# A change to a kernel

A Trainium2 kernel in raw Bass. Each change is traced through the code before it is run; then its result is given, and at the end why.

## The inputs

From the reference program:

~~~python
kernel_name = 'mk_decoder_preln_d1_seqx_r8_63d117'
~~~

The reference program's inputs, by name, type and shape:

~~~text
x: float32 [4, 512, 128]
ctx_1024: float32 [4, 77, 128]
L0_attn_wq: float32 [1024, 128]
L0_attn_wk: float32 [1024, 128]
L0_attn_wv: float32 [1024, 128]
L0_attn_wo: float32 [128, 1024]
L0_xattn_Wq: float32 [128, 128]
L0_xattn_bq: float32 [128]
L0_xattn_Wk: float32 [128, 128]
L0_xattn_bk: float32 [128]
L0_xattn_Wv: float32 [128, 128]
L0_xattn_bv: float32 [128]
L0_xattn_Wo: float32 [128, 128]
L0_xattn_bo: float32 [128]
L0_xattn_raw_thresholds: float32 [16, 1, 1]
L0_ffn_router_w: float32 [8, 128]
L0_ffn_experts_bias: float32 [8]
L0_ffn_w1: float32 [8, 128, 256]
L0_ffn_w3: float32 [8, 128, 256]
L0_ffn_w2: float32 [8, 256, 128]
L0_ffn_sw1: float32 [1, 128, 256]
L0_ffn_sw3: float32 [1, 128, 256]
L0_ffn_sw2: float32 [1, 256, 128]
~~~

## The kernel

This version passes the check below. Parts that the changes do not touch are left out, as marked.

~~~python
from contextlib import ExitStack
import concourse.bass as bass
from concourse import mybir
# ... lines 4 to 9 stand in the diff
P = 128
# ... lines 11 to 16 stand in the diff
HG = 8
PT = HG * GT
PARTS = B * S // PT
KB = POS // P
STEPS = HG * KB
LAG_ST, LAG_DG, LAG_SM = 3, 8, 9
VL = DH + 2
XH, XD, XK = 16, 8, 77
XF = XH * XK
XC = (XF + P - 1) // P
XL = XF - (XC - 1) * P
E, HID = 8, 256
HC = (E + 1) * HID // P
def wait_for(eng, sem, count):
    if not (isinstance(count, int) and count <= 0):
        eng.wait_ge(sem, count)
class Chain:
    def __init__(self, eng, sem):
        self.eng, self.sem, self.count = eng, sem, 0
    def link(self, instruction):
        self.count += 1
        instruction.then_inc(self.sem, 1)
        return instruction
    def wait(self):
        self.eng.wait_ge(self.sem, self.count)
def statistics(dve, chain, x, stats, moments, rstd, work, root_wanted, root_ready):
    for t in range(NT):
        chain.link(dve.bn_stats(stats[:, t, :], x[:, t, :]))
    chain.wait()
    for t in range(NT):
        chain.link(dve.bn_aggr(moments[:, t, :], stats[:, t, :]))
    chain.wait()
    var = work[:, 0, :]
    dve.tensor_scalar(var, moments[:, :, 1], EPS, None, ALU.add).then_inc(root_wanted, 1)
    dve.wait_ge(root_ready, 1)
    chain.link(dve.reciprocal(rstd[:, 0, :], work[:, 2, :]))
    chain.wait()
    chain.link(dve.tensor_tensor(work[:, 1, :], rstd[:, 0, :], rstd[:, 0, :], ALU.mult))
    chain.wait()
    chain.link(dve.tensor_tensor(work[:, 1, :], work[:, 1, :], var, ALU.mult))
    chain.wait()
    chain.link(dve.tensor_scalar(work[:, 1, :], work[:, 1, :], -0.5, 1.5, ALU.mult, ALU.add))
    chain.wait()
    chain.link(dve.tensor_tensor(rstd[:, 1, :], rstd[:, 0, :], work[:, 1, :], ALU.mult))
    chain.wait()
def normalize(dve, chain, x, stats, moments, rstd, work, xn, root_wanted, root_ready, xn_ready):
    statistics(dve, chain, x, stats, moments, rstd, work, root_wanted, root_ready)
    for t in range(NT):
        last = dve.tensor_scalar(xn[:, t, :], x[:, t, :], moments[:, t, 0:1],
                                 rstd[:, 1, t:t + 1], ALU.subtract, ALU.mult)
    last.then_inc(xn_ready, 1)
def transpose_tokens(pe, xn, ident, banks, xn_ready, xnT_full, xnT_ready):
    pe.wait_ge(xn_ready, 1)
    for q in range(NT // 4):
        if q >= 2:
            pe.wait_ge(xnT_ready, q - 1)
        for i in range(4):
            last = pe.transpose(banks[:, q % 2, i * P:(i + 1) * P], xn[:, 4 * q + i, :], ident[:])
        last.then_inc(xnT_full, 1)
def round_tokens(act, banks, xnT_hi, xnT_full, xnT_hi_ready):
    for q in range(NT // 4):
        act.wait_ge(xnT_full, q + 1)
        act.activation(xnT_hi[:, q * 512:(q + 1) * 512], banks[:, q % 2, :], ACT.Copy).then_inc(xnT_hi_ready, 1)
def token_rests(dve, banks, xnT_hi, xnT_lo, xnT_hi_ready, xnT_ready):
    for q in range(NT // 4):
        cols = slice(q * 512, (q + 1) * 512)
        dve.wait_ge(xnT_hi_ready, q + 1)
        dve.tensor_tensor(xnT_lo[:, cols], banks[:, q % 2, :], xnT_hi[:, cols].bitcast(F32),
                          ALU.subtract).then_inc(xnT_ready, 1)
# ... lines 86 to 93 left out
def self_attention(nc, sb, psum, sem, t):
# ... lines 95 to 106 left out
    p_hi, p_lo = sb("p_hi", [P, 4, POS], F32R), sb("p_lo", [P, 4, POS], F32R)
# ... lines 108 to 117 left out
    ident = t["ident"]
    w_raw = attn[:].rearrange("p a b -> p (a b)").rearrange("p (w c d) -> p w c d", w=2, c=C)
    sc = psum("scores", [P, 2, POS], F32)
    st = psum("scoresT", [P, 2, POS], F32)
    ov = psum("out_and_sum", [P, 2, POS], F32)
# ... lines 123 to 132 left out
    st_full, p_hi_ready, p_lo_ready = sem("st_full"), sem("p_hi_ready"), sem("p_lo_ready")
    ov_full, div_step, inv_ready, attn_ready = sem("ov_full"), sem("div_step"), sem("inv_ready"), sem("attn_ready")
    wo_full = sem("wo_full")
    def freed(job, part):
        kind, i = job
# ... lines 138 to 150 left out
    with nc.Block() as block:
        @block.sync
        def _(sp):
# ... lines 154 to 161 left out
        def _(pool):
# ... lines 163 to 184 left out
        def _(act):
# ... lines 186 to 191 left out
            def evacuate(job, slot, bank, part):
                kind, i = job
# ... lines 194 to 231 left out
        def _(dve):
# ... lines 233 to 235 left out
            def tokens(target):
                for i in range(PT // P):
                    tile = bass.ds(target * (PT // P) + i, 1)
                    last = dve.tensor_scalar(xn[:, i, :], x[:, tile, :].rearrange("p o d -> p (o d)"),
# ... lines 240 to 251 left out
            def rest(job, slot, bank, part):
                kind, i = job
                half = pj[:, bank, :].rearrange("p (w g t) -> p w g t", w=2, g=HG)
# ... lines 255 to 297 left out
            def steps(part, slot, has_before, has_next):
                jobs = jobs_of(has_before, has_next)
# ... lines 300 to 322 left out
        def _(pe):
            pe.wait_ge(w_loaded, 48)
            def project(job, target, bank, free, part):
                kind, i = job
                if free is not None:
                    wait_for(pe, *free)
                if kind == "xt":
                    pe.wait_ge(xn_ready, target + 1)
                    last = pe.transpose(pj[:, bank, 0:P], xn[:, i, :], ident[:])
                elif kind == "qk":
# ... lines 333 to 335 left out
                    for w in range(2):
                        out = pj[:, bank, w * PT:(w + 1) * PT]
                        hi = w_hi[:, w, i].rearrange("p o d -> p (o d)")
                        lo = w_lo[:, w, i].rearrange("p o d -> p (o d)")
                        pe.matmul(out, hi, xT_hi[:], start=True, stop=False)
                        pe.matmul(out, hi, xT_lo[:], start=False, stop=False)
                        last = pe.matmul(out, lo, xT_hi[:], start=False, stop=True)
                elif kind == "v":
# ... lines 344 to 346 left out
                    for e in range(2):
                        gl = 2 * i + e
                        for j in range(4):
                            last = pe.matmul(pj[GT * j:GT * j + GT, bank, e * 256:(e + 1) * 256],
                                             x_part[:, gl * GT:(gl + 1) * GT], wv[:, :, j, :], start=True, stop=True)
                else:
                    pe.wait_ge(attn_ready, (target + 1) * HG)
                    for c in range(C // 2):
                        last = pe.matmul(pj[:, bank, 0:D], attn[:, c, i * P:(i + 1) * P], woT[:, c, :],
                                         start=(c == 0), stop=(c == C // 2 - 1))
                    last.then_inc(wo_full, 1)
                    return
                last.then_inc(job_full, 1)
# ... lines 360 to 365 left out
            def weighted(m, ml, g):
                b, gl = ml % KB, ml // KB % HG
                pe.wait_ge(p_hi_ready, m + 1)
                if b == 0:
                    wait_for(pe, attn_ready, g - 1)
                hi = v_hi[:, gl, b].rearrange("p o d -> p (o d)")
                pe.matmul(ov[:, gl % 2, :], hi, p_hi[:, ml % 4, :], start=(b == 0), stop=False)
                pe.matmul(ov[0:VL, gl % 2, :], v_lo[:, gl, b], p_hi[:, ml % 4, :], start=False, stop=False)
                pe.wait_ge(p_lo_ready, m + 1)
                last = pe.matmul(ov[:, gl % 2, :], hi, p_lo[:, ml % 4, :], start=False, stop=(b == KB - 1))
                if b == KB - 1:
                    last.then_inc(ov_full, 1)
            def scores_t_of(part, k, slot):
# ... lines 379 to 382 left out
                keys = flat(1)[:, b * P:(b + 1) * P]
                out = st[:, k % 2, :]
                wait_for(pe, p_hi_ready, part * STEPS + k - 1)
# ... lines 386 to 391 left out
            def steps(part, slot, has_before, has_next):
                jobs = jobs_of(has_before, has_next)
                order = list(jobs)
                for k in range(STEPS):
# ... lines 396 to 405 left out
                    if k in jobs:
# ... lines 407 to 410 left out
                        project(jobs[k], target, n % 2, free, part)
            pe.wait_ge(wv_loaded, 32)
            for n, job in enumerate(FIRST_JOBS):
                project(job, 0, n % 2, freed(FIRST_JOBS[n - 2], -1) if n >= 2 else None, -1)
            pe.wait_ge(qk_ready, C)
            pe.wait_ge(ones_ready, 3)
            for m in range(LAG_SM):
                scores(m, m, 0)
            for m in range(LAG_ST):
                scores_t_of(0, m, 0)
# ... lines 421 to 428 stand in the diff
    plan, reader = [], {}
    for round_ in range(-1, B + 1):
        for kind, i, banks in PREP:
            batch = round_ - 1 if kind == "wo" else round_ + 1
            if 0 <= batch < B:
                needs = max([reader[b] + 1 for b in banks if b in reader], default=0)
                for b in banks:
                    reader[b] = len(plan)
                plan.append((kind, i, batch, banks, needs, round_))
    return plan
PLAN = prepare_plan()
def rows_of(j):
    return P if j < XC - 1 else XL
def cross_attention(nc, sb, psum, sem, t):
    x, ident = t["x"], t["ident"]
    xn = sb("xn2", [P, NT, D], F32)
    xnT_hi, xnT_lo = sb("xnT2_hi", [P, B * S], F32R), sb("xnT2_lo", [P, B * S], F32R)
    stats, moments = sb("stats2", [P, NT, 6], F32), sb("moments2", [P, NT, 2], F32)
    rstd, work = sb("rstd2", [P, 2, NT], F32), sb("work2", [P, 3, NT], F32)
    wqT, wkT, wvT, woT = (sb(f"x{n}", [P, D], F32) for n in ("wqT", "wkT", "wvT", "woT"))
    wq_hi, wq_lo = sb("xwq_hi", [P, D], F32R), sb("xwq_lo", [P, D], F32R)
    bias = sb("xbias", [P, 3], F32)
    bo = sb("bo", [P, D], F32)
    ctxT = sb("ctxT", [P, B, XK], F32)
# ... lines 453 to 470 stand in the diff
    pb = psum("prepare", [P, 3, S], F32)
    ov, z = psum("out2", [P, S], F32), psum("sum2", [P, S], F32)
    w_in, c_in, h_in, rep_in = sem("xw_loaded"), sem("ctx_loaded"), sem("heads_loaded"), sem("rep_loaded")
    root_wanted, root_ready, dve_chain = sem("root_wanted2"), sem("root_ready2"), sem("dve_chain2")
    xn_ready, xnT_full, xnT_hi_ready, xnT_ready = sem("xn_ready2"), sem("xnT_full2"), sem("xnT_hi_ready2"), sem("xnT_ready2")
    w_hi_ready, w_ready, head_row_ready = sem("xw_hi_ready"), sem("xw_ready"), sem("head_row_ready")
    sum_ready, first_full, k_ready, k_hi_ready, k_split = sem("sum_ready"), sem("first_full"), sem("k_ready"), sem("k_hi_ready"), sem("k_split")
# ... lines 478 to 488 stand in the diff
        @block.sync
        def _(sp):
            for dst, src in ((wqT, "xwqT_in"), (wkT, "xwkT_in"), (wvT, "xwvT_in"), (woT, "xwoT_in"), (bias, "xbias_in")):
                sp.dma_start(dst[:], t[src]).then_inc(w_in, 16)
            sp.dma_start(ctxT[:], t["ctxT_in"]).then_inc(c_in, 16)
            sp.dma_start(thr[:, 0:1], t["thr_in"]).then_inc(c_in, 16)
            sp.dma_start(head_row[:], t["head_row_in"]).then_inc(h_in, 16)
            sp.dma_start(head_col[:], t["head_col_in"]).then_inc(h_in, 16)
            sp.dma_start(bo[:], t["bo_in"].partition_broadcast(P)).then_inc(h_in, 16)
            sp.dma_start(own_head[:], t["own_head_in"]).then_inc(h_in, 16)
# ... lines 499 to 504 stand in the diff
                w, half = part // 2, slice(8 * (part % 2), 8 * (part % 2) + 8)
                src, dst = ((k_hi, keys_hi), (k_lo, keys_lo))[w]
                pool.tensor_tensor(dst[:, b % 2, half, :],
                                   src[:, b, :].bitcast(F32).rearrange("p (o k) -> p o k", o=1).broadcast_to([P, 8, XK]),
                                   head_col[:, half].rearrange("p (h o) -> p h o", o=1).broadcast_to([P, 8, XK]),
                                   ALU.mult).then_inc(keys_ready, 1)
            pool.wait_ge(h_in, 64)
            pool.wait_ge(k_split, 1)
            for part in range(4):
                keys(0, part)
# ... lines 515 to 528 stand in the diff
            act.activation(thr[:, 3:4], thr[:, 2:3], ACT.Exp).then_inc(thr_step, 1)
            act.wait_ge(thr_step, 1)
            act.activation(thr[:, 4:5], thr[:, 3:4], ACT.Ln, bias=1.0).then_inc(thr_step, 1)
            act.wait_ge(root_wanted, 1)
            act.activation(work[:, 2, :], work[:, 0, :], ACT.Sqrt).then_inc(root_ready, 1)
            act.wait_ge(w_in, 80)
            act.activation(wq_hi[:], wqT[:], ACT.Copy).then_inc(w_hi_ready, 1)
            act.wait_ge(h_in, 64)
            act.activation(head_row_r[:], head_row[:], ACT.Copy).then_inc(head_row_ready, 1)
            act.wait_ge(k_ready, 1)
            act.activation(k_hi[:], k_all[:], ACT.Copy).then_inc(k_hi_ready, 1)
            act.wait_ge(setup_read, 1)
            round_tokens(act, pb, xnT_hi, xnT_full, xnT_hi_ready)
# ... lines 542 to 560 stand in the diff
            dve.wait_ge(c_in, 32)
            chain.link(dve.tensor_scalar(thr[:, 1:2], thr[:, 0:1], -1.0, None, ALU.mult))
            dve.tensor_reduce(ctx_sum[:], ctxT[:], AX.X, ALU.add).then_inc(sum_ready, 1)
            chain.wait()
# ... lines 565 to 569 left out
            chain.link(dve.tensor_tensor(thr[:, 1:2], thr[:, 4:5], thr[:, 5:6], ALU.add))
            chain.wait()
            dve.tensor_scalar(thr[:, 0:1], thr[:, 1:2], XD ** 0.5, None, ALU.mult).then_inc(thr_done, 1)
            dve.wait_ge(first_full, 1)
            dve.wait_ge(w_in, 80)
            dve.tensor_scalar(k_all[:].rearrange("p b k -> p (b k)"), pb[:, 0, 0:B * XK], bias[:, 1:2], None,
                              ALU.add).then_inc(k_ready, 1)
            dve.tensor_copy(v_sum[:], pb[:, 1, 0:B])
            dve.wait_ge(w_hi_ready, 1)
            dve.tensor_tensor(wq_lo[:], wqT[:], wq_hi[:].bitcast(F32), ALU.subtract).then_inc(w_ready, 1)
            dve.wait_ge(k_ready, 1)
            dve.wait_ge(k_hi_ready, 1)
            dve.tensor_tensor(k_lo[:], k_all[:], k_hi[:].bitcast(F32), ALU.subtract).then_inc(k_split, 1)
            dve.wait_ge(thr_full, 1)
            dve.tensor_copy(thr_col[:, 0:XC - 1], pb[:, 2, 0:XC - 1])
            dve.tensor_copy(thr_col[0:XL, XC - 1:XC], pb[0:XL, 2, XC - 1:XC]).then_inc(setup_read, 1)
            dve.wait_ge(setup_read, 1)
            token_rests(dve, pb, xnT_hi, xnT_lo, xnT_hi_ready, xnT_ready)
            def read(n, kind, i, b, banks):
                dve.wait_ge(prep_full, n + 1)
                if kind == "q":
                    dve.wait_ge(q_hi_ready, b + 1)
# ... lines 592 to 605 stand in the diff
                        last = dve.tensor_reduce(neg_max[:, i, heads], pb[:, c, 0:w].rearrange("p (h k) -> p h k", k=XK),
                                                 AX.X, ALU.max, negate=True)
                elif kind == "turn":
                    last = dve.tensor_copy(neg_maxT[:, b % 2, :], pb[0:XH, 0, :])
                else:
                    if b == 0:
                        dve.wait_ge(bo_added, 1)
# ... lines 613 to 650 stand in the diff
            pe.wait_ge(c_in, 32)
            pe.wait_ge(h_in, 64)
            pe.wait_ge(sum_ready, 1)
            pe.matmul(pb[:, 0, 0:B * XK], wkT[:], ctxT[:].rearrange("p b k -> p (b k)"), start=True, stop=True)
            pe.matmul(pb[:, 1, 0:B], wvT[:], ctx_sum[:], start=True, stop=True).then_inc(first_full, 1)
            pe.wait_ge(thr_done, 3)
            for j in range(XC):
                r = rows_of(j)
                last = pe.matmul(pb[0:r, 2, j:j + 1], head_row[:, j * P:j * P + r], thr[:, 0:1], start=True, stop=True)
            last.then_inc(thr_full, 1)
            pe.wait_ge(setup_read, 1)
            transpose_tokens(pe, xn, ident, pb, xn_ready, xnT_full, xnT_ready)
            def prepare(n, kind, i, b, banks, needs):
                wait_for(pe, prep_read, needs)
                if kind == "q":
                    if b == 0:
                        pe.wait_ge(w_ready, 1)
                    at = slice(b * S, (b + 1) * S)
                    pe.matmul(pb[:, 0, :], wq_hi[:], xnT_hi[:, at], start=True, stop=False)
                    pe.matmul(pb[:, 0, :], wq_hi[:], xnT_lo[:, at], start=False, stop=False)
                    last = pe.matmul(pb[:, 0, :], wq_lo[:], xnT_hi[:, at], start=False, stop=True)
                elif kind == "v":
                    if i == 0:
                        pe.wait_ge(rep_in, 64)
                    for c, j in enumerate(V_CHUNKS[i]):
                        r = rows_of(j)
                        last = pe.matmul(pb[0:r, banks[0], c * D:(c + 1) * D], ctx_rep[:, b, j * P:j * P + r], wvT[:],
                                         start=True, stop=True)
                elif kind == "max":
                    if i == 0:
                        pe.wait_ge(q_hi_ready, b + 1)
                        pe.wait_ge(keys_ready, 4 * b + 4)
                    for c, heads in enumerate(cuts):
                        w = (heads.stop - heads.start) * XK
                        last = pe.matmul(pb[:, c, 0:w], q_hi[:, b % 2, i * P:(i + 1) * P],
                                         keys_hi[:, b % 2, heads, :].rearrange("p h k -> p (h k)"), start=True, stop=True)
                elif kind == "turn":
                    pe.wait_ge(prep_read, index["max", 3, b] + 1)
                    for i in range(4):
                        last = pe.transpose(pb[0:XH, 0, i * P:(i + 1) * P], neg_max[:, i, :], ident[:])
                else:
                    pe.wait_ge(outT_ready, b + 1)
                    for i in range(4):
                        last = pe.matmul(pb[:, banks[0], i * D:(i + 1) * D], out_T[:, i * P:(i + 1) * P], woT[:],
                                         start=True, stop=True)
                last.then_inc(prep_full, 1)
            flat = lambda a, b: a[:, b % 2].rearrange("p h k -> p (h k)")
# ... lines 698 to 704 stand in the diff
                pe.matmul(out, flat(keys_hi, b)[:, cut], q_hi[:, b % 2, :], start=True, stop=False)
                pe.matmul(out, flat(keys_hi, b)[:, cut], q_lo[:, b % 2, :], start=False, stop=False)
# ... lines 707 to 751 stand in the diff
    hit, cw = sb("hit", [P, 2, NT, E], F32), sb("cw", [P, NT, E], F32)
# ... lines 753 to 759 stand in the diff
    logits_full, gap_ready, gap_e_ready, cw_ready = sem("logits_full"), sem("gap_ready"), sem("gap_e_ready"), sem("cw_ready")
    gu_full, gate_ready, hidden_ready = sem("gu_full"), sem("gate_ready"), sem("hidden_ready")
    y_full, y_added, stored = sem("y_full"), sem("y_added"), sem("stored")
    NE = E + 1
# ... lines 764 to 794 stand in the diff
                for c in range(HC):
                    n = b * HC + c
                    act.wait_ge(gu_full, n + 1)
                    act.activation(gate[:, c % 3, :], g[:, c % 3, :], ACT.Silu).then_inc(gate_ready, 1)
        @block.vector
        def _(dve):
            chain = Chain(dve, dve_chain)
            normalize(dve, chain, x, stats, moments, rstd, work, xn, root_wanted, root_ready, xn_ready)
# ... lines 803 to 811 stand in the diff
            chain.link(dve.tensor_tensor(logits[:], y[:, 0, 0:NT * E].rearrange("p (t e) -> p t e", e=E),
                                         row(route_bias[:]), ALU.add))
            chain.wait()
            for i in range(NT):
                chain.link(dve.max(top[:, i, :], logits[:, i, :]))
            chain.wait()
            dve.tensor_tensor(gap[:], top[:, :, 1], top[:, :, 0], ALU.subtract).then_inc(gap_ready, 1)
            for i in range(NT):
                chain.link(dve.max_index(place[:, i, :], top[:, i, :], logits[:, i, :]))
            chain.wait()
# ... lines 822 to 824 left out
            chain.wait()
            chain.link(dve.reciprocal(weight[:, 0, :], gap_e[:, 1, :]))
            chain.wait()
# ... lines 828 to 830 left out
            chain.wait()
            for i in range(2):
                chain.link(dve.tensor_tensor(hit[:, i], hit[:, i], col(weight[:, i, :]), ALU.mult))
            chain.wait()
            dve.tensor_tensor(cw[:], hit[:, 0], hit[:, 1], ALU.add).then_inc(cw_ready, 1)
            dve.wait_ge(cw_ready, 1)
            with dve.Fori(0, B) as b:
                def add(e):
                    dve.wait_ge(y_full, b * NE + e + 1)
                    tiles = bass.ds(b * 4, 4)
                    if e > 0:
                        dve.wait_ge(y_added, b * NE + e)
                    if e == E:
                        last = dve.tensor_tensor(x[:, tiles, :], x[:, tiles, :],
                                                 y[:, e % 2, :].rearrange("p (t d) -> p t d", t=4), ALU.add)
                    else:
                        for i in range(4):
                            tile = bass.ds(b * 4 + i, 1)
                            rows = x[:, tile, :].rearrange("p o d -> p (o d)")
                            last = dve.scalar_tensor_tensor(out=rows, in0=y[:, e % 2, i * D:(i + 1) * D],
                                                            scalar=cw[:, tile, e:e + 1].rearrange("p o e -> p (o e)"),
                                                            in1=rows, op0=ALU.mult, op1=ALU.add)
                    last.then_inc(y_added, 1)
                for c in range(HC):
                    n = b * HC + c
                    dve.wait_ge(gate_ready, n + 1)
                    dve.tensor_tensor(hidden[:, c % 3, :], gate[:, c % 3, :], u[:, c % 3, :],
                                      ALU.mult).then_inc(hidden_ready, 1)
                    if c >= 3 and c % 2 == 1:
                        add((c - 3) // 2)
                add(E)
        @block.tensor
        def _(pe):
            transpose_tokens(pe, xn, ident, g, xn_ready, xnT_full, xnT_ready)
            pe.wait_ge(xnT_ready, 4)
            pe.wait_ge(router_ready, 1)
            for i in range(NT):
                cut, out = slice(i * P, (i + 1) * P), y[:, 0, i * E:(i + 1) * E]
                pe.matmul(out, xnT_hi[:, cut], router_hi[:], start=True, stop=False)
# ... lines 870 to 883 stand in the diff
                    pe.matmul(out, up_hi[:, e, w, half], xnT_hi[:, at], start=True, stop=False)
                    pe.matmul(out, up_hi[:, e, w, half], xnT_lo[:, at], start=False, stop=False)
                    last = pe.matmul(out, up_lo[:, e, w, half], xnT_hi[:, at], start=False, stop=True)
                last.then_inc(gu_full, 1)
            def down_project(b, c):
                e = c // 2
                pe.wait_ge(hidden_ready, b * HC + c + 1)
                if c % 2 == 0:
                    if e >= 2:
                        pe.wait_ge(y_added, b * NE + e - 1)
                    else:
                        pe.wait_ge(y_added, b * NE)
                        pe.wait_ge(cw_ready, 1)
                for i in range(4):
                    last = pe.matmul(y[:, e % 2, i * D:(i + 1) * D], hidden[:, c % 3, i * P:(i + 1) * P],
                                     down[:, c, :], start=(c % 2 == 0 and i == 0), stop=(c % 2 == 1),
                                     skip_group_check=True)
                if c % 2 == 1:
                    last.then_inc(y_full, 1)
            with pe.Fori(0, B) as b:
                for c in range(HC + 2):
                    if c < HC:
                        up_project(b, c)
                    if c >= 2:
                        down_project(b, c - 2)
def build(nc, t):
# ... lines 910 to 916 stand in the diff
                      lambda n: all_.enter_context(nc.semaphore(n)), t)
def kernel(**inputs):
    import numpy as np
    import concourse.bacc as bacc
# ... lines 921 to 954 left out
    for name, a in arrays.items():
        a = np.ascontiguousarray(a)
        feeds[f"in_{name}"] = a
        t[f"{name}_in"] = nc.dram_tensor(f"in_{name}", a.shape, F32, kind="ExternalInput").ap()
# ... lines 959 to 964 left out
~~~

## The check

Each version is built for the chip and then run in the instruction-level simulator with its race detector on. The run must end, and the outputs must be finite and agree with the reference within bounds. A version can fail by a data race, a semaphore race, a deadlock, NaN or inf, wrong values, a read of memory that it has not written, or a refusal by the build. The simulator fills memory that was never written with NaN and refuses most reads of bytes that still belong to an earlier tile. The race detector takes semaphore waits and drains, with what follows from them, as order. Queue order serves between TensorE's matmuls and transposes, except in the row-tile case below; on another engine it does not order a compute instruction's write after an earlier compute instruction's read, whatever the distance. It also counts as data races, when nothing orders them, two engines on one PSUM bank and 32-partition quadrant, reads included; two matmuls from different row tiles of one tiling mode into one bank and quadrant; and two Pool instructions in which different Q7 cores both read or both write the same 16 partitions, the cores being counted from each operand's start partition. A wait on an engine's compute instruction covers its earlier compute instructions. Most reads of SBUF or PSUM bytes last written under another tensor's name are refused, padding included.

## Change 1, to the kernel above

~~~diff
--- before.py
+++ after.py
@@ -4,6 +4,7 @@
 F32 = mybir.dt.float32
 F32R = mybir.dt.float32r
 U32 = mybir.dt.uint32
+BF16 = mybir.dt.bfloat16
 ALU = mybir.AluOpType
 ACT = mybir.ActivationFunctionType
 AX = mybir.AxisListType
@@ -11,6 +12,7 @@
 B, S, D = 4, 512, 128
 NT = B * S // P
 EPS = 1e-5
+MASKED = -1e30
 C, DH = 16, 64
 GT = 32
 POS = GT * C
@@ -421,8 +423,9 @@
             for_parts(pe, steps)
             for i in range(2):
                 project(("wo", i), PARTS - 1, i, freed(("wo", i), PARTS - 1), PARTS)
-PREP = [("v", 0, (0,)), ("v", 1, (1,)), ("v", 2, (2,)), ("q", 0, (0,)), ("wo", 0, (1,)),
-        ("max", 0, (0, 1, 2)), ("max", 1, (0, 1, 2)), ("max", 2, (0, 1, 2)), ("max", 3, (0, 1, 2)), ("turn", 0, (0,))]
+PREP = [("v", 0, (0,)), ("v", 1, (1,)), ("v", 2, (2,)), ("q", 0, (0,)),
+        ("max", 0, (0, 1, 2)), ("max", 1, (0, 1, 2)), ("max", 2, (0, 1, 2)), ("max", 3, (0, 1, 2)), ("turn", 0, (0,)),
+        ("wo", 0, (1,))]
 V_CHUNKS = [range(0, 4), range(4, 8), range(8, XC)]
 MAX_HEADS = [range(0, 6), range(6, 12), range(12, 16)]
 def prepare_plan():
@@ -453,18 +456,20 @@
     ctx_rep = sb("ctx_rep", [P, B, XF], F32)
     ctx_sum, v_sum = sb("ctx_sum", [P, B], F32), sb("v_sum", [P, B], F32)
     own_head = sb("own_head", [P, XC, D], F32)
+    own_head_r = sb("own_head_r", [P, XC, D], F32R)
     head_row, head_row_r = sb("head_row", [XH, XF], F32), sb("head_row_r", [XH, XF], F32R)
     head_col = sb("head_col", [P, XH], F32)
     k_all = sb("k_all", [P, B, XK], F32)
     k_hi, k_lo = sb("k_hi", [P, B, XK], F32R), sb("k_lo", [P, B, XK], F32R)
     keys_hi, keys_lo = sb("keys_hi", [P, 2, XH, XK], F32R), sb("keys_lo", [P, 2, XH, XK], F32R)
-    vals = sb("vals", [P, 2, XC, D], F32)
+    vals = sb("vals", [P, XC, D], F32)
+    vals_hi, vals_lo = sb("vals_hi", [P, 2, XC, D], F32R), sb("vals_lo", [P, 2, XC, D], F32R)
     q_hi, q_lo = sb("q2_hi", [P, 2, S], F32R), sb("q2_lo", [P, 2, S], F32R)
     neg_max, neg_maxT = sb("neg_max2", [P, 4, XH], F32), sb("neg_maxT", [XH, 2, S], F32R)
     thr = sb("thr", [XH, 6], F32)
     thr_col = sb("thr_col", [P, XC], F32)
-    mask = sb("mask", [P, 3, S], mybir.dt.bfloat16)
-    e, p = sb("e", [P, 3, S], F32), sb("p", [P, 3, S], F32)
+    ident_b, mask = sb("ident_b", [P, P], BF16), sb("mask", [P, 3, S], BF16)
+    e, p_hi, p_lo = sb("e", [P, 2, S], F32), sb("e_hi", [P, 4, S], F32R), sb("e_lo", [P, 4, S], F32R)
     none, total, inv, num = (sb(n, [P, S], F32) for n in ("none", "total", "inv", "num"))
     out_T = sb("out_T", [P, S], F32)
     sc = psum("scores2", [P, 3, S], F32)
@@ -478,11 +483,17 @@
     thr_step, thr_done, thr_full, setup_read = sem("thr_step"), sem("thr_done"), sem("thr_full"), sem("setup_read")
     bo_added, keys_ready = sem("bo_added"), sem("keys_ready")
     prep_full, prep_read, q_hi_ready = sem("prep_full"), sem("prep_read"), sem("q2_hi_ready")
-    raw_full, mask_ready, shifted, e_ready, p_ready = sem("raw_full"), sem("mask_ready"), sem("shifted"), sem("e_ready"), sem("p_ready")
+    raw_full, mask_ready, shifted, p_hi_ready, p_lo_ready = sem("raw_full"), sem("mask_ready"), sem("shifted"), sem("e_hi_ready"), sem("e_lo_ready")
+    vals_hi_ready, vals_ready = sem("vals_hi_ready"), sem("vals_ready")
     group_read, num_ready, outT_ready = sem("group_read"), sem("num_ready"), sem("outT_ready")
-    chunk_done = sem("chunk_done")
+    chunk_done, consts_ready = sem("chunk_done"), sem("consts_ready")
     index = {(kind, i, batch): n for n, (kind, i, batch, *_) in enumerate(PLAN)}
     cuts = [slice(h.start, h.stop) for h in MAX_HEADS]
+    def v_pieces(i):
+        js = V_CHUNKS[i]
+        if js.stop < XC:
+            return [(P, slice(js.start, js.stop))]
+        return [(P, slice(js.start, XC - 1)), (XL, slice(XC - 1, XC))]
     def prep_of(round_):
         return [(n, *j[:4], j[4]) for n, j in enumerate(PLAN) if j[5] == round_]
     with nc.Block() as block:
@@ -499,6 +510,14 @@
             for b in range(B):
                 src = t["ctxT_in"][:, b, :].rearrange("p (o k) -> p o k", o=1).broadcast_to([P, XH, XK])
                 sp.dma_start(ctx_rep[:, b, :].rearrange("p (h k) -> p h k", h=XH), src).then_inc(rep_in, 16)
+            sp.dma_start(t["router"][:], t["router_in"]).then_inc(t["loaded"], 16)
+            sp.dma_start(t["route_bias"][:], t["route_bias_in"].partition_broadcast(P)).then_inc(t["loaded"], 16)
+            sp.dma_start(t["expert_no"][:], t["expert_no_in"].partition_broadcast(P)).then_inc(t["loaded"], 16)
+            for w in range(2):
+                sp.dma_start(t["up"][:, 0:E, w, :], t[f"up{w}_in"]).then_inc(t["loaded"], 16)
+                sp.dma_start(t["up"][:, E, w, :], t[f"shared{w}_in"]).then_inc(t["loaded"], 16)
+            sp.dma_start(t["down"][:, 0:2 * E, :], t["down_in"]).then_inc(t["loaded"], 16)
+            sp.dma_start(t["down"][:, 2 * E:HC, :], t["shared_down_in"]).then_inc(t["loaded"], 16)
         @block.gpsimd
         def _(pool):
             def keys(b, part):
@@ -515,14 +534,24 @@
             pool.wait_ge(xn_ready, 1)
             pool.tensor_tensor(x[:], x[:], bo[:].rearrange("p (o d) -> p o d", o=1).broadcast_to([P, NT, D]),
                                ALU.add).then_inc(bo_added, 1)
-            for b in range(B):
-                for j in range(XC):
-                    n, r = b * XC + j, rows_of(j)
-                    if 1 <= j < 5 and b + 1 < B:
-                        keys(b + 1, j - 1)
-                    pool.wait_ge(e_ready, n + 1)
-                    wait_for(pool, chunk_done, n - 2)
-                    pool.tensor_tensor(p[0:r, n % 3], e[0:r, n % 3], mask[0:r, n % 3], ALU.mult).then_inc(p_ready, 1)
+            def values_low(b, i):
+                pool.wait_ge(vals_hi_ready, b * len(V_CHUNKS) + i + 1)
+                for r, js in v_pieces(i):
+                    last = pool.tensor_tensor(vals_lo[0:r, b % 2, js], vals[0:r, js], vals_hi[0:r, b % 2, js].bitcast(F32),
+                                              ALU.subtract)
+                last.then_inc(vals_ready, 1)
+            for i in range(len(V_CHUNKS)):
+                values_low(0, i)
+            for n in range(B * XC):
+                b, j, r = n // XC, n % XC, rows_of(n % XC)
+                if b + 1 < B:
+                    if j < 4:
+                        keys(b + 1, j)
+                    elif j < 4 + len(V_CHUNKS):
+                        values_low(b + 1, j - 4)
+                pool.wait_ge(p_hi_ready, n + 1)
+                pool.tensor_tensor(p_lo[0:r, n % 4], e[0:r, n % 2], p_hi[0:r, n % 4].bitcast(F32), ALU.subtract)\
+                    .then_inc(p_lo_ready, 1)
         @block.scalar
         def _(act):
             act.wait_ge(thr_done, 2)
@@ -542,19 +571,33 @@
             def q_high(n, b):
                 act.wait_ge(prep_full, n + 1)
                 act.activation(q_hi[:, b % 2, :], pb[:, 0, :], ACT.Identity, bias=bias[:, 0:1]).then_inc(q_hi_ready, 1)
-            for round_ in range(-1, B):
-                if round_ >= 0:
-                    for j in range(XC):
-                        n, r = round_ * XC + j, rows_of(j)
-                        if j == 4 and round_ + 1 < B:
-                            q_high(index["q", 0, round_ + 1], round_ + 1)
-                        act.wait_ge(shifted, n + 1)
-                        wait_for(act, p_ready, n - 2)
-                        act.activation(e[0:r, n % 3], sc[0:r, n % 3], ACT.Exp, scale=XD ** -0.5).then_inc(e_ready, 1)
-                    act.wait_ge(num_ready, round_ + 1)
-                    act.activation(out_T[:], num[:], ACT.Identity, bias=bias[:, 2:3]).then_inc(outT_ready, 1)
-                else:
-                    q_high(index["q", 0, 0], 0)
+            def values_high(b, i):
+                act.wait_ge(prep_read, index["v", i, b] + 1)
+                for r, js in v_pieces(i):
+                    last = act.activation(vals_hi[0:r, b % 2, js], vals[0:r, js], ACT.Copy)
+                last.then_inc(vals_hi_ready, 1)
+            def outputs(b):
+                act.wait_ge(num_ready, b + 1)
+                act.activation(out_T[:], num[:], ACT.Identity, bias=bias[:, 2:3]).then_inc(outT_ready, 1)
+            act.activation(ident_b[:], ident[:], ACT.Copy)
+            act.activation(own_head_r[:], own_head[:], ACT.Copy).then_inc(consts_ready, 1)
+            for i in range(len(V_CHUNKS)):
+                values_high(0, i)
+            q_high(index["q", 0, 0], 0)
+            for n in range(B * XC):
+                b, j, r = n // XC, n % XC, rows_of(n % XC)
+                if b + 1 < B:
+                    if 1 <= j < 1 + len(V_CHUNKS):
+                        values_high(b + 1, j - 1)
+                    if j == 4:
+                        q_high(index["q", 0, b + 1], b + 1)
+                if j == 8 and b > 0:
+                    outputs(b - 1)
+                act.wait_ge(shifted, n + 1)
+                wait_for(act, p_lo_ready, n - 1)
+                act.activation(e[0:r, n % 2], sc[0:r, n % 3], ACT.Exp, scale=XD ** -0.5)
+                act.activation(p_hi[0:r, n % 4], sc[0:r, n % 3], ACT.Exp, scale=XD ** -0.5).then_inc(p_hi_ready, 1)
+            outputs(B - 1)
         @block.vector
         def _(dve):
             chain = Chain(dve, dve_chain)
@@ -592,14 +635,11 @@
                     last = dve.scalar_tensor_tensor(out=q_lo[:, b % 2, :], in0=pb[:, 0, :], scalar=bias[:, 0:1],
                                                     in1=q_hi[:, b % 2, :].bitcast(F32), op0=ALU.add, op1=ALU.subtract)
                 elif kind == "v":
-                    js = V_CHUNKS[i]
-                    full = min(js.stop, XC - 1)
-                    last = dve.tensor_tensor(vals[:, b % 2, js.start:full, :],
-                                             pb[:, banks[0], 0:(full - js.start) * D].rearrange("p (j d) -> p j d", d=D),
-                                             own_head[:, js.start:full, :], ALU.mult)
-                    if full < js.stop:
-                        last = dve.tensor_tensor(vals[0:XL, b % 2, full, :], pb[0:XL, banks[0], (full - js.start) * D:][:, 0:D],
-                                                 own_head[0:XL, full, :], ALU.mult)
+                    wait_for(dve, vals_ready, b * len(V_CHUNKS))
+                    for r, js in v_pieces(i):
+                        at = (js.start - V_CHUNKS[i].start) * D
+                        last = dve.tensor_tensor(vals[0:r, js], pb[0:r, banks[0], at:at + (js.stop - js.start) * D]
+                                                 .rearrange("p (j d) -> p j d", d=D), own_head[0:r, js], ALU.mult)
                 elif kind == "max":
                     for c, heads in enumerate(cuts):
                         w = (heads.stop - heads.start) * XK
@@ -613,38 +653,42 @@
                     last = dve.tensor_tensor(x[:, 4 * b:4 * b + 4, :], x[:, 4 * b:4 * b + 4, :],
                                              pb[:, banks[0], :].rearrange("p (t d) -> p t d", t=4), ALU.add)
                 last.then_inc(prep_read, 1)
-            def finish(b):
-                dve.wait_ge(chunk_done, (b + 1) * XC)
-                chain.link(dve.tensor_scalar(none[:], z[:], 0.0, None, ALU.is_equal))
-                chain.wait()
-                chain.link(dve.scalar_tensor_tensor(out=total[:], in0=none[:], scalar=float(XK), in1=z[:],
-                                                    op0=ALU.mult, op1=ALU.add))
-                wait_for(dve, outT_ready, b)
-                dve.scalar_tensor_tensor(out=num[:], in0=none[:], scalar=v_sum[:, b:b + 1], in1=ov[:],
-                                         op0=ALU.mult, op1=ALU.add).then_inc(group_read, 1)
-                chain.wait()
-                chain.link(dve.reciprocal(inv[:], total[:]))
-                chain.wait()
-                dve.wait_ge(group_read, b + 1)
-                dve.tensor_tensor(num[:], num[:], inv[:], ALU.mult).then_inc(num_ready, 1)
+            def finish(b, stage):
+                half = slice(S // 2 * (stage - 1), S // 2 * stage)
+                if stage == 0:
+                    dve.wait_ge(chunk_done, (b + 1) * XC)
+                    chain.link(dve.tensor_scalar(none[:], z[:], 0.0, None, ALU.is_equal))
+                    chain.wait()
+                    chain.link(dve.scalar_tensor_tensor(out=total[:], in0=none[:], scalar=float(XK), in1=z[:],
+                                                        op0=ALU.mult, op1=ALU.add))
+                    wait_for(dve, outT_ready, b)
+                    dve.scalar_tensor_tensor(out=num[:], in0=none[:], scalar=v_sum[:, b:b + 1], in1=ov[:],
+                                             op0=ALU.mult, op1=ALU.add).then_inc(group_read, 1)
+                elif stage < 3:
+                    chain.wait()
+                    chain.link(dve.reciprocal(inv[:, half], total[:, half]))
+                else:
+                    chain.wait()
+                    dve.wait_ge(group_read, b + 1)
+                    dve.tensor_tensor(num[:], num[:], inv[:], ALU.mult).then_inc(num_ready, 1)
             for n, kind, i, b, banks, _ in prep_of(-1):
                 read(n, kind, i, b, banks)
-            for round_ in range(B + 1):
-                jobs = prep_of(round_)
-                for j in range(XC if round_ < B else 0):
-                    n, r = round_ * XC + j, rows_of(j)
-                    dve.wait_ge(raw_full, n + 1)
-                    wait_for(dve, p_ready, n - 2)
-                    dve.tensor_scalar(mask[0:r, n % 3], sc[0:r, n % 3], thr_col[0:r, j:j + 1], None,
-                                      ALU.is_gt).then_inc(mask_ready, 1)
-                    for n_, kind, i, b, banks, _ in jobs:
-                        if PREP.index((kind, i, banks)) == j:
-                            read(n_, kind, i, b, banks)
-                if round_ < B:
-                    finish(round_)
-                else:
-                    for n_, kind, i, b, banks, _ in jobs:
-                        read(n_, kind, i, b, banks)
+            for n in range(B * XC):
+                b, j, r = n // XC, n % XC, rows_of(n % XC)
+                if b > 0 and j == 3:
+                    finish(b - 1, 0)
+                dve.wait_ge(raw_full, n + 1)
+                dve.tensor_scalar(mask[0:r, n % 3], sc[0:r, n % 3], thr_col[0:r, j:j + 1], MASKED,
+                                  ALU.is_le, ALU.mult).then_inc(mask_ready, 1)
+                for job in prep_of(b):
+                    if PREP.index((job[1], job[2], job[4])) == j:
+                        read(*job[:5])
+                if b > 0 and 4 <= j < 7:
+                    finish(b - 1, j - 3)
+            for stage in range(4):
+                finish(B - 1, stage)
+            for job in prep_of(B):
+                read(*job[:5])
         @block.tensor
         def _(pe):
             pe.wait_ge(w_in, 80)
@@ -698,7 +742,7 @@
             def raw(b, j):
                 n, r = b * XC + j, rows_of(j)
                 cut = slice(j * P, j * P + r)
-                wait_for(pe, e_ready, n - 2)
+                wait_for(pe, p_hi_ready, n - 2)
                 if j == 0:
                     pe.wait_ge(prep_read, index["turn", 0, b] + 1)
                 out = sc[0:r, n % 3, :]
@@ -707,45 +751,55 @@
                 pe.matmul(out, flat(keys_lo, b)[:, cut], q_hi[:, b % 2, :], start=False, stop=True).then_inc(raw_full, 1)
             def shift(b, j):
                 n, r = b * XC + j, rows_of(j)
+                out = sc[0:r, n % 3, :]
                 pe.wait_ge(mask_ready, n + 1)
-                pe.matmul(sc[0:r, n % 3, :], head_row_r[:, j * P:j * P + r], neg_maxT[:, b % 2, :], start=False,
-                          stop=True, skip_group_check=True).then_inc(shifted, 1)
+                pe.matmul(out, head_row_r[:, j * P:j * P + r], neg_maxT[:, b % 2, :], start=False, stop=False,
+                          skip_group_check=True)
+                pe.matmul(out, ident_b[0:r, 0:r], mask[0:r, n % 3, :], start=False, stop=True,
+                          skip_group_check=True).then_inc(shifted, 1)
             def weighted(b, j):
                 n, r = b * XC + j, rows_of(j)
-                pe.wait_ge(p_ready, n + 1)
-                if j == 0:
+                first, last = j == 0, j == XC - 1
+                hi, lo = p_hi[0:r, n % 4, :], p_lo[0:r, n % 4, :]
+                if first:
                     wait_for(pe, group_read, b)
-                pe.matmul(ov[:], vals[0:r, b % 2, j, :], p[0:r, n % 3, :], start=(j == 0), stop=(j == XC - 1))
-                last = pe.matmul(z[:], own_head[0:r, j, :], p[0:r, n % 3, :], start=(j == 0), stop=(j == XC - 1))
-                last.then_inc(chunk_done, 1)
+                    pe.wait_ge(vals_ready, (b + 1) * len(V_CHUNKS))
+                pe.wait_ge(p_hi_ready, n + 1)
+                pe.matmul(ov[:], vals_hi[0:r, b % 2, j, :], hi, start=first, stop=False)
+                pe.matmul(ov[:], vals_lo[0:r, b % 2, j, :], hi, start=False, stop=False)
+                pe.matmul(z[:], own_head_r[0:r, j, :], hi, start=first, stop=False)
+                pe.wait_ge(p_lo_ready, n + 1)
+                pe.matmul(ov[:], vals_hi[0:r, b % 2, j, :], lo, start=False, stop=last)
+                pe.matmul(z[:], own_head_r[0:r, j, :], lo, start=False, stop=last).then_inc(chunk_done, 1)
             pe.wait_ge(xnT_ready, 4)
             for job in prep_of(-1):
                 prepare(*job)
             pe.wait_ge(head_row_ready, 1)
-            for b in range(B):
-                for j in range(XC + 2):
-                    if j < XC:
-                        raw(b, j)
-                        for job in prep_of(b):
-                            if PREP.index((job[1], job[2], job[4])) == j:
-                                prepare(*job)
-                    if 1 <= j <= XC:
-                        shift(b, j - 1)
-                    if j >= 2:
-                        weighted(b, j - 2)
+            pe.wait_ge(consts_ready, 1)
+            for n in range(B * XC + 3):
+                if n < B * XC:
+                    raw(n // XC, n % XC)
+                    for job in prep_of(n // XC):
+                        if PREP.index((job[1], job[2], job[4])) == n % XC:
+                            prepare(*job)
+                if 1 <= n <= B * XC:
+                    shift((n - 1) // XC, (n - 1) % XC)
+                if n >= 3:
+                    weighted((n - 3) // XC, (n - 3) % XC)
             for job in prep_of(B):
                 prepare(*job)
+EXPERT_WEIGHTS = {"up": [P, E + 1, 2, HID],
+                  "down": [P, HC, D], "router": [P, E], "route_bias": [P, E], "expert_no": [P, E]}
+EXPERT_LOADS = 9
 def mixture(nc, sb, psum, sem, t):
     x, ident = t["x"], t["ident"]
     xn = sb("xn3", [P, NT, D], F32)
     xnT_hi, xnT_lo = sb("xnT3_hi", [P, B * S], F32R), sb("xnT3_lo", [P, B * S], F32R)
     stats, moments = sb("stats3", [P, NT, 6], F32), sb("moments3", [P, NT, 2], F32)
     rstd, work = sb("rstd3", [P, 2, NT], F32), sb("work3", [P, 3, NT], F32)
-    up = sb("up", [P, E + 1, 2, HID], F32)
+    up, down, router, route_bias, expert_no = (t[n] for n in EXPERT_WEIGHTS)
     up_hi, up_lo = sb("up_hi", [P, E + 1, 2, HID], F32R), sb("up_lo", [P, E + 1, 2, HID], F32R)
-    down = sb("down", [P, HC, D], F32)
-    router, router_hi, router_lo = sb("router", [P, E], F32), sb("router_hi", [P, E], F32R), sb("router_lo", [P, E], F32R)
-    route_bias, expert_no = sb("route_bias", [P, E], F32), sb("expert_no", [P, E], F32)
+    router_hi, router_lo = sb("router_hi", [P, E], F32R), sb("router_lo", [P, E], F32R)
     logits, top, place = sb("logits", [P, NT, E], F32), sb("top", [P, NT, 8], F32), sb("place", [P, NT, 8], U32)
     place_f = sb("place_f", [P, NT, 2], F32)
     gap, gap_e, weight = sb("gap", [P, NT], F32), sb("gap_e", [P, 2, NT], F32), sb("weight", [P, 2, NT], F32)
@@ -753,7 +807,7 @@
     gate = sb("gate", [P, 3, S], F32)
     hidden = sb("hidden", [P, 3, S], F32)
     g, u, y = psum("g", [P, 3, S], F32), psum("u", [P, 3, S], F32), psum("y", [P, 2, S], F32)
-    w_in, router_in, up_in = sem("down_loaded"), sem("router_loaded"), sem("up_loaded")
+    loaded, all_loaded = t["loaded"], 16 * EXPERT_LOADS
     root_wanted, root_ready, dve_chain = sem("root_wanted3"), sem("root_ready3"), sem("dve_chain3")
     xn_ready, xnT_full, xnT_hi_ready, xnT_ready = sem("xn_ready3"), sem("xnT_full3"), sem("xnT_hi_ready3"), sem("xnT_ready3")
     router_hi_ready, router_ready, up_hi_ready, up_ready = sem("router_hi_ready"), sem("router_ready"), sem("up_hi_ready"), sem("up_ready")
@@ -764,31 +818,26 @@
     with nc.Block() as block:
         @block.sync
         def _(sp):
-            sp.dma_start(router[:], t["router_in"]).then_inc(router_in, 16)
-            sp.dma_start(route_bias[:], t["route_bias_in"].partition_broadcast(P)).then_inc(router_in, 16)
-            sp.dma_start(expert_no[:], t["expert_no_in"].partition_broadcast(P)).then_inc(router_in, 16)
-            for w in range(2):
-                sp.dma_start(up[:, 0:E, w, :], t[f"up{w}_in"]).then_inc(up_in, 16)
-                sp.dma_start(up[:, E, w, :], t[f"shared{w}_in"]).then_inc(up_in, 16)
-            sp.dma_start(down[:, 0:2 * E, :], t["down_in"]).then_inc(w_in, 16)
-            sp.dma_start(down[:, 2 * E:HC, :], t["shared_down_in"]).then_inc(w_in, 16)
             with sp.Fori(0, B) as b:
                 sp.wait_ge(y_added, (b + 1) * NE)
                 sp.dma_start(t["out"][:, bass.ds(b * 4, 4), :], x[:, bass.ds(b * 4, 4), :]).then_inc(stored, 16)
             sp.wait_ge(stored, 16 * B)
         @block.gpsimd
         def _(pool):
-            pass
+            for n in range(NE):
+                pool.wait_ge(up_hi_ready, n + 1)
+                pool.tensor_tensor(up_lo[:, n], up[:, n], up_hi[:, n].bitcast(F32), ALU.subtract).then_inc(up_ready, 1)
         @block.scalar
         def _(act):
             act.wait_ge(root_wanted, 1)
             act.activation(work[:, 2, :], work[:, 0, :], ACT.Sqrt).then_inc(root_ready, 1)
-            act.wait_ge(router_in, 48)
+            act.wait_ge(loaded, all_loaded)
             act.activation(router_hi[:], router[:], ACT.Copy).then_inc(router_hi_ready, 1)
-            act.wait_ge(up_in, 64)
-            for n in range(NE):
+            for n in range(3):
                 act.activation(up_hi[:, n], up[:, n], ACT.Copy).then_inc(up_hi_ready, 1)
             round_tokens(act, g, xnT_hi, xnT_full, xnT_hi_ready)
+            for n in range(3, NE):
+                act.activation(up_hi[:, n], up[:, n], ACT.Copy).then_inc(up_hi_ready, 1)
             act.wait_ge(gap_ready, 1)
             act.activation(gap_e[:, 0, :], gap[:], ACT.Exp).then_inc(gap_e_ready, 1)
             with act.Fori(0, B) as b:
@@ -803,9 +852,7 @@
             dve.wait_ge(router_hi_ready, 1)
             dve.tensor_tensor(router_lo[:], router[:], router_hi[:].bitcast(F32), ALU.subtract).then_inc(router_ready, 1)
             token_rests(dve, g, xnT_hi, xnT_lo, xnT_hi_ready, xnT_ready)
-            for n in range(NE):
-                dve.wait_ge(up_hi_ready, n + 1)
-                dve.tensor_tensor(up_lo[:, n], up[:, n], up_hi[:, n].bitcast(F32), ALU.subtract).then_inc(up_ready, 1)
+            dve.wait_ge(loaded, all_loaded)
             row = lambda a: a.rearrange("p (o e) -> p o e", o=1).broadcast_to([P, NT, E])
             col = lambda a: a.rearrange("p (t o) -> p t o", o=1).broadcast_to([P, NT, E])
             dve.wait_ge(logits_full, 1)
@@ -870,14 +917,15 @@
                 pe.matmul(out, xnT_lo[:, cut], router_hi[:], start=False, stop=False)
                 last = pe.matmul(out, xnT_hi[:, cut], router_lo[:], start=False, stop=True)
             last.then_inc(logits_full, 1)
-            pe.wait_ge(up_ready, NE)
-            pe.wait_ge(w_in, 32)
+            pe.wait_ge(loaded, all_loaded)
             def up_project(b, c):
                 e, half = c // 2, slice(c % 2 * P, c % 2 * P + P)
                 if c >= 3:
                     pe.wait_ge(hidden_ready, b * HC + c - 2)
                 else:
                     wait_for(pe, hidden_ready, b * HC)
+                if c % 2 == 0:
+                    pe.wait_ge(up_ready, e + 1)
                 at = bass.ds(b * S, S)
                 for w, bank in enumerate((g, u)):
                     out = bank[:, c % 3, :]
@@ -910,7 +958,11 @@
     with ExitStack() as all_:
         t["x"] = all_.enter_context(nc.sbuf_tensor("x_res", [P, NT, D], F32))
         t["ident"] = all_.enter_context(nc.sbuf_tensor("ident", [P, P], F32))
+        t["loaded"] = all_.enter_context(nc.semaphore("experts_loaded"))
         for layer in (self_attention, cross_attention, mixture):
+            if layer is cross_attention:
+                for name, shape in EXPERT_WEIGHTS.items():
+                    t[name] = all_.enter_context(nc.sbuf_tensor(name, shape, F32))
             with ExitStack() as own:
                 layer(nc, lambda n, s, d: own.enter_context(nc.sbuf_tensor(n, s, d)),
                       lambda n, s, d: own.enter_context(nc.psum_tensor(n, s, d)),
~~~

### Trace

1. The hunks, in order.
- `BF16` and `MASKED = -1e30` are added.
- `PREP`: `("wo", 0, (1,))` moves from index 4 to index 9, so the `max` jobs and `turn` move up by one.
- Cross-attention buffers: `own_head_r`, single-slot `vals`, two-slot `vals_hi`/`vals_lo`, `ident_b`, `e` with 2 slots, `p_hi`/`p_lo` with 4 slots.
- Semaphores: `p_hi_ready`, `p_lo_ready`, `vals_hi_ready`, `vals_ready`, `consts_ready`; helper `v_pieces`.
- sync: nine expert loads on `loaded`.
- Pool: `values_low` and `p_lo`.
- ACT: `values_high`, a flat loop over n, two Exps per chunk, `outputs(b-1)` at j=8.
- DVE: `v` reads go to `vals`, additive mask, `finish` in four stages.
- PE: `raw` wait, two-matmul `shift`, five-matmul `weighted` with lag 3, flat loop.
- Mixture: weights come from `t`, `up_lo` moves to Pool, per-expert `up_ready` waits.
- `build`: outer-scope weights and `loaded`.

2. Space. Does cross-attention still fit with the expert weights resident? Outer bytes: x 8192, ident 512, up 18432, down 9216, three of 32, giving 36448. The cross-attention tensors sum to about 165.8 KB (ctx_rep 19712, keys 19712, vals with hi/lo 25600, xn and xnT 24576, p_hi/p_lo/e 20480, and so on). The total is near 202250 against about 212992. It fits by about 10 KB.

3. Expert loads. `loaded` receives 3 + 4 + 2 = 9 DMAs, 144 in all, and the mixture's direct waits on it are for 144. DVE reads `router` behind `router_hi_ready`, which ACT raises after that wait. Pool reads `up` behind `up_hi_ready`, which is also behind it. The full increment means that the data has landed. Both halves of `up` and of `down` are written: E of 9, and 16 of 18. Sound.

4. Mask arithmetic. `is_le` times -1e30 gives 0 or -1e30, which bf16 holds approximately. The identity matmul adds it to scores in the same bank; `raw` has set the written bits there, so `start=False` accumulates. Exp of about -3.5e29 saturates to 0, so `z == 0` still detects an all-masked row. The operands are bf16 with bf16. Row tiles all start at partition 0. No fault here.

5. Slot reuse. `e` slot n%2 was last read by Pool at n-2; ACT waits `p_lo_ready >= n-1`. Closed. `p_hi` slot n%4 was read by `weighted(n-4)` in PE iteration n-1; ACT waits for `shift(n)`, issued in iteration n+1. TensorE matmuls complete in program order, so this is covered, and `p_lo` follows through `p_hi_ready`. Mask slot n%3 was read by `shift(n-3)` in iteration n-2, before `raw(n)`, for which DVE waits. Score bank n%3: `raw(n)` waits `p_hi_ready >= n-2`, which is the Exp pair of n-3. Closed.

6. `vals_hi` slots. Could `values_high(b+1, 2)` overwrite chunks 8 and 9 of batch b-1 before they are read? `weighted(10b-1)` is in PE iteration 10b+2. ACT calls this piece at j=3, after `exp(10b+2)`, which waited on `shift(10b+2)` in iteration 10b+3. Ordered. Pieces 0 and 1 wait on the prep reads of v0 and v1. Their matmuls are in iterations 10b and 10b+1, later than `weighted` of j=3 (iteration 10b-4) and of j=7 (iteration 10b). Single-slot `vals` is guarded by `vals_ready >= 3b`. Closed.

7. Prep schedule after moving `wo`. The indices are v0=0, v1=1, v2=2, q=3, max0=4, ..., turn=8, wo=9. PE iteration n issues, in this order: `raw(n)`, the prep job whose index is n%10, `shift(n-1)`, `weighted(n-3)`. Round -1 is straight-line: ACT runs `values_high(0, ..)` and `q_high(index["q", 0, 0], 0)`, and PE and DVE follow. The q read gets `q_hi_ready` 1, and max0..3 and turn proceed. No stall.

8. Round 0, by hand, preparing batch 1.
- PE n=0: raw(0), v0.
- PE n=1: raw(1), v1, shift(0).
- PE n=2: raw(2), v2, shift(1).
- PE n=3: raw(3), which waits `p_hi_ready >= 1`; then the q matmuls into pb bank 0; shift(2); weighted(0). ACT's `values_high(1, 0..2)` at j=1..3 wait for v reads, which DVE makes after mask(0..2). These all progress.

9. PE n=4: does the job after q still find its data? `raw(4)` waits `p_hi_ready >= 2`, which is met. The job at index 4 is now max0, batch 1, banks (0,1,2). `wait_for(pe, prep_read, needs)` has needs = index of q for batch 1, plus 1, because q was the last reader of bank 0. Also `pe.wait_ge(q_hi_ready, b + 1)` with b=1 needs 2. Both stand before `shift(3)` on the in-order TensorE stream.

10. Who raises `q_hi_ready` to 2? Only `q_high(index["q", 0, 1], 1)`, which ACT reaches at `if j == 4`, after finishing n=3. At n=3 ACT executes `act.wait_ge(shifted, n + 1)`, needing 4. `shifted` reaches 4 only with `shift(3)`, which PE issues in iteration 4 after `prepare(max0)`. DVE has done mask(3) and sits in `read(q)` at `dve.wait_ge(q_hi_ready, b + 1)`, also 2, so `prep_read` cannot advance either. The cycle is PE max0 → ACT `q_high` at j=4 → ACT `exp(3)` → PE `shift(3)` → behind PE max0.

11. Was this cycle there before? Formerly index 4 was `wo` on bank 1, absent in round 0, and max0 stood at index 5. `shift(3)` was issued in iteration 4, so ACT reached `q_high` before PE blocked. Moving `wo` removed that one-iteration slack while ACT's `j == 4` stayed.

12. Other parts. In the mixture the `up_ready` waits e+1 reach 9 at c=16, and Pool raises 9. ACT's remaining `up_hi` copies follow `round_tokens` and depend on nothing later. `finish(b-1, 0)` at j=3 needs `weighted(10b-1)` from iteration 10b+2, which is reachable. None of this comes before the stall.

13. Weighing. The wait cycle is met at n=4 of the first round on every schedule. No race or unwritten read was found before it, and no printed operand looks refusable. The forecast is a deadlock among TensorE, ScalarE and VectorE in cross-attention.

Verdict before the run: it deadlocks (chance of passing: 2 in 100).

### Result

The version deadlocked.

~~~text
DeadlockException: Deadlock detected!
simulate(): machine quiescent with 29 timeline(s) still parked — deadlock:
  core 0 I-5784: parked on SemWait { wait: SyncWait { sync_type: semaphore, id: 162, ant_name: Some("e_hi_ready"), wait_mode: sem_ge_imm, wait_value: Some(4), wait_reg: None }, receive_overhead_ns: 35 }
  core 0 I-5938: parked on SemWait { wait: SyncWait { sync_type: semaphore, id: 161, ant_name: Some("shifted"), wait_mode: sem_ge_imm, wait_value: Some(4), wait_reg: None }, receive_overhead_ns: 4 }
  core 0 I-6257: parked on SemWait { wait: SyncWait { sync_type: semaphore, id: 158, ant_name: Some("q2_hi_ready"), wait_mode: sem_ge_imm, wait_value: Some(2), wait_reg: None }, receive_overhead_ns: 7 }
[cut]
~~~

## Trying a fix

Step 10 found it. `shifted` at 4 is ScalarE before the Exp pair of n=3, `e_hi_ready` at 4 is Pool's n=3 wait, and `q2_hi_ready` at 2 is TensorE's `max` or VectorE's q read; the cut message does not say which. `q_high` must precede that `shifted` wait.

~~~diff
--- before.py
+++ after.py
@@ -590,5 +590,5 @@
                     if 1 <= j < 1 + len(V_CHUNKS):
                         values_high(b + 1, j - 1)
-                    if j == 4:
+                    if j == 3:
                         q_high(index["q", 0, b + 1], b + 1)
                 if j == 8 and b > 0:
~~~

At j=3 `q_high` needs only the q matmuls, which TensorE issues in iteration 3 before `shift(2)`. VectorE then reads q after mask 3, so `max` 0 and `shift(3)` follow. The old `q_hi` slot was last read by the previous batch's `raw`, ordered through `shifted`. Pool's fourth keys part needs only the Exp pair of n=2. Counts and space stay the same. A later fault hidden by the stall, such as wrong values, remains the risk. Chance of passing: 90 in 100.

The patched version passed the check.

The run confirms the cycle and its cure in the simulator; the patched version was not run on a chip. Nothing of the change is given up, though chunk 3's Exp pair now follows `q_high`. The code settles which engine holds the `q2_hi_ready` wait: TensorE stands earlier, at `wait_for(pe, prep_read, needs)`, so of the two named only VectorE can hold it. One sentence needs correcting. "must precede" is too strong: issuing `shift` before `prepare` would also break the cycle.

## Why change 1 failed

On an in-order engine, a wait holds back everything queued behind it, so a producer has to stand before any wait that depends on work queued behind its consumer. The code's own stream order and semaphore waits give this rule. Before the change `max` 0 had index 5, and iteration 4 of round 0, which had no prep job, let `shift` of chunk 3 through first.

A chip would hang too: the code's waits are unsatisfiable, which the Trainium skill's page "Debugging Trainium Hangs" lists as a cause of kernel hangs. Not run on a chip.

The trace in hindsight. The forecast of the trace was right. Step 10 decided it, resting on the iteration order set down in steps 7 to 9, and step 11 names the slack that the place of `wo` gave in round 0, where `wo` itself is absent because its batch would be -1. Recounted: 36448 outer bytes, 144 on `loaded`, index 4 for `max` 0. The patched version keeps the additive mask, the single-slot `vals`, the four-slot `p_hi` and the early expert loads, so the closures of steps 2 to 6 and 12 agree with its pass in the simulator.

To carry over. When a job is moved or dropped from a schedule that several in-order engines index by position, recompute where each engine reaches the neighbouring jobs, and check that every producer's slot comes before the wait that depends on work queued behind its consumer. Include the rounds in which the moved job is absent.
